# A change to a kernel

A Trainium2 kernel in raw Bass. Each change is traced through the code before it is run; then its result is given, and at the end why.

## The inputs

The reference program's inputs, by name, type and shape:

~~~text
x: float32 [1250, 1024]
src: int32 [20000]
dst: int32 [20000]
edge_type_8: int32 [20000]
L0_gnn_rms_w: float32 [1024]
L0_gnn_W_down: float32 [1024, 256]
L0_gnn_Wl: float32 [256, 256]
L0_gnn_Wr: float32 [256, 256]
L0_gnn_att: float32 [4, 64]
L0_gnn_W_up: float32 [256, 1024]
L1_gnn_W: float32 [1024, 1024]
L1_gnn_a: float32 [1, 2048]
L2_gnn_weight: float32 [8, 1024, 1024]
L2_gnn_root: float32 [1024, 1024]
L2_gnn_bias: float32 [1024]
L2_gnn_w_gate: float32 [2048, 1024]
L2_gnn_b_gate: float32 [1024]
L3_gnn_W: float32 [1024, 1024]
L3_gnn_b: float32 [1024]
~~~

## The kernel

This version passes the check below. Parts that the changes do not touch are left out, as marked.

~~~python
import concourse.bass as bass
from concourse import mybir
from contextlib import ExitStack
F32 = mybir.dt.float32
F32R = mybir.dt.float32r
F16 = mybir.dt.float16
I32 = mybir.dt.int32
ALU = mybir.AluOpType
ACT = mybir.ActivationFunctionType
AX = mybir.AxisListType
P = 128
N = 1250
D = 1024
E = 20000
NT = -(-N // P)
NP = NT * P
# ... lines 17 to 20 left out
HID, H, DH = 256, 4, 64
HK = HID // P
EP = 125
EC = E // EP
G = 4
# ... lines 26 to 34 left out
FAR = 1.0e30
# ... lines 36 to 42 left out
    def sem(self, name):
        self.sems.append(self.nc.alloc_semaphore(name))
        return self.sems[-1]
# ... lines 46 to 48 left out
class Count:
    def __init__(self, sem):
        self.sem, self.n = sem, 0
    def up(self, instruction, by=1):
        instruction.then_inc(self.sem, by)
        self.n += by
        return self.n
class LayerNormRelu:
    def __init__(self, ctx, nc, tag, ps, src_tiles=None):
        def sem(name):
            return ctx.sem(f"{tag}_{name}")
        def sb(name, shape, dt):
            return ctx.enter_context(nc.sbuf_tensor(f"{tag}_{name}", shape, dt))
        self.nc, self.ps = nc, ps
# ... lines 63 to 71 left out
    def turn(self, pe, ident, b):
        pe.wait_ge(self.h_ready, b + 1)
        for half in range(2):
            if b >= 2:
                pe.wait_ge(self.lo_ready, 2 * (b - 2) + half + 1)
            for k in range(4):
                last = self.nc.tensor.transpose(self.ps[2 * (b % 2) + half][:, k * P:(k + 1) * P],
                                                self.h[:, b % 2, (4 * half + k) * P:(4 * half + k + 1) * P], ident)
            last.then_inc(self.turned, 1)
    def part_hi(self, act, b):
        for half in range(2):
# ... lines 83 to 85 left out
            self.nc.scalar.activation(self.hi[:, b % 2, 4 * half:4 * half + 4, :].rearrange("p k n -> p (k n)"),
                                      self.ps[2 * (b % 2) + half][:, :], ACT.Copy).then_inc(self.hi_ready, 1)
    def part_lo(self, dve, b):
        for half in range(2):
            dve.wait_ge(self.hi_ready, 2 * b + half + 1)
            self.nc.vector.tensor_tensor(self.lo[:, b % 2, 4 * half:4 * half + 4, :].rearrange("p k n -> p (k n)"),
                                         self.ps[2 * (b % 2) + half][:, :],
                                         self.hi[:, b % 2, 4 * half:4 * half + 4, :].rearrange("p k n -> p (k n)").bitcast(F32),
                                         ALU.subtract).then_inc(self.lo_ready, 1)
# ... lines 95 to 108 left out
class Norm:
# ... lines 110 to 121 left out
    def vector(self, dve):
# ... lines 123 to 126 left out
        self.nc.vector.scalar_tensor_tensor(out=self.shift[:, :], in0=self.mv[:, :, 0], scalar=-1.0, in1=self.rstd[:, :],
                                            op0=ALU.mult, op1=ALU.mult).then_inc(self.s_ready, 1)
# ... lines 129 to 132 left out
def act_h(nc, act, ln, X, s, b):
    if b >= 2:
        act.wait_ge(ln.turned, 2 * (b - 2) + 2)
    nc.scalar.activation(ln.h[:, b % 2, :], X[:, b, :], ACT.Relu, bias=s.shift[:, b:b + 1],
                         scale=s.rstd[:, b:b + 1]).then_inc(ln.h_ready, 1)
class Weights:
    def __init__(self, ctx, nc, tag, dram, width=D, slots=4):
        def sem(name):
            return ctx.sem(f"{tag}_{name}")
# ... lines 142 to 148 left out
    def load(self, sp, ks=range(KD)):
# ... lines 150 to 153 left out
    def part_hi(self, act, k):
        act.wait_ge(self.loaded[k % self.slots], 16 * (k // self.slots + 1))
        self.nc.scalar.activation(self.hi[:, k, :], self.stage[:, k % self.slots, :], ACT.Copy).then_inc(self.hi_out, 1)
    def part_lo(self, dve, k):
        dve.wait_ge(self.hi_out, k + 1)
        self.nc.vector.tensor_tensor(self.lo[:, k, :], self.stage[:, k % self.slots, :], self.hi[:, k, :].bitcast(F32),
                                     ALU.subtract).then_inc(self.lo_out, 1)
def row_broadcast(dram_row, width):
    return dram_row.rearrange("(a n) -> a n", a=1).to_broadcast([P, width])
def edge_phase(nc, a, t, cst, X, ps, keep, st):
    with Phase(nc) as ctx:
        def sb(name, shape, dt=F32):
            return ctx.enter_context(nc.sbuf_tensor("e_" + name, shape, dt))
        def sem(name):
            return ctx.sem("e_" + name)
        ident, tri, ones_w = cst["ident"], cst["tri"], cst["weigh"]
# ... lines 170 to 195 left out
        mult = [sb(f"mult{q}", [P, G]) for q in range(2)]
# ... lines 197 to 204 left out
        logit = sb("logit", [P, G, H])
        pay = [sb(f"pay{u}", [P, G, PAY]) for u in range(2)]
        s_x = [sem(f"x_in{i}") for i in range(NT)]
        s_w, s_edges, s_rms = sem("w_in"), sem("edges_in"), sem("rms_in")
# ... lines 209 to 217 left out
        s_chain, s_self, s_iota, s_selfidx = sem("v_chain"), sem("self_pay_ready"), sem("iota"), sem("self_idx_ready")
# ... lines 219 to 226 left out
        keep_xl, mult8, idx8 = keep["xl"], keep["mult8"], keep["idx8"]
        n_zero = [(pairs, NP * NP * PAY), (typed, R * NP * NP)]
# ... lines 229 to 241 left out
        def _(sp):
# ... lines 243 to 252 left out
            for j, w in enumerate(("L0_gnn_Wl", "L0_gnn_Wr")):
                sp.dma_start(wlr[:, :, j * HID:(j + 1) * HID], a[w].rearrange("(k p) n -> p k n", p=P)).then_inc(s_w, 16)
            sp.dma_start(att[:, :], row_broadcast(a["L0_gnn_att"].rearrange("h d -> (h d)"), HID)).then_inc(s_w, 16)
# ... lines 256 to 269 left out
            with nc.allow_non_contiguous_dma(reason="one row of the table per node"):
                for b in range(NT):
                    rows = pairs[b * P * (NP + 1):(b * P + P - 1) * (NP + 1) + 1:NP + 1, :]
# ... lines 273 to 277 left out
        def _(pool):
# ... lines 279 to 292 left out
            def put(i, u, first=False):
# ... lines 294 to 298 left out
                for j in range(G):
                    pool.indirect_dma_start(out=pairs[:, :], out_offset=bass.IndirectOffsetOnAxis(ap=pair_idx[u % 2][:, j:j + 1], axis=0),
                                            in_=pay[u % 2][:, j, :], in_offset=None, compute_op=ALU.add).then_inc(s_put, 16)
# ... lines 302 to 316 left out
        def _(act):
            for k in range(KD):
                act.wait_ge(s_rms_done, k + 1)
                nc.scalar.activation(wd.hi[:, k, :], wd.stage[:, k % wd.slots, :], ACT.Copy).then_inc(wd.hi_out, 1)
# ... lines 321 to 324 left out
            for b in range(-1, NT + 3):
                if b == 1:
                    act.wait_ge(s_w, 48)
                    nc.scalar.activation(wlr_hi[:, :, :], wlr[:, :, :], ACT.Copy).then_inc(s_wl_hi, 1)
# ... lines 329 to 336 left out
                if 0 <= b - 2 < NT:
# ... lines 338 to 342 left out
                    nc.scalar.activation(xd[:, c % 2, :], ps[(4, 7)[c % 2]][:, 0:HID], ACT.Copy, scale=rrms[:, c:c + 1]).then_inc(s_xd, 1)
# ... lines 344 to 346 left out
                    nc.scalar.activation(xd_hi[:, c % 2, :, :].rearrange("p k n -> p (k n)"), ps[5][:, 0:HID], ACT.Copy).then_inc(s_xdhi, 1)
                if 0 <= b - 3 < NT:
# ... lines 349 to 354 left out
                    nc.scalar.activation(xlr[:, c % XB, :].rearrange("p (t n) -> p t n", t=2)[:, :, 0:HID],
                                         ps[6][:, :].rearrange("p (t n) -> p t n", t=2), ACT.Copy).then_inc(s_xl, 1)
            def keys_out(n, q):
                act.wait_ge(s_krow, n + 1)
                act.wait_ge(s_eq, n + 1)
                nc.scalar.activation(krow[q][:, :], ps[q][:, :], ACT.Copy).then_inc(s_krow_out, 1)
            nc.scalar.sem_inc(s_krow_out, 2)
            with act.Fori(0, CH // U) as i:
                for u in range(U):
# ... lines 364 to 367 left out
                    nc.scalar.activation(gv[u % 2][:, :, :], gl[u][:, :, 0:HID], ACT.Relu, scale=0.8).then_inc(s_relu, 1)
        @block.vector
        def _(dve):
            chain = Count(s_chain)
            def link(ins):
                chain.up(ins)
                dve.wait_ge(s_chain, chain.n)
# ... lines 375 to 377 left out
            for k in range(KD):
                dve.wait_ge(wd.loaded[k % wd.slots], 16 * (k // wd.slots + 1))
                nc.vector.tensor_scalar(wd.stage[:, k % wd.slots, :], wd.stage[:, k % wd.slots, :], rms[:, k:k + 1], None, ALU.mult).then_inc(s_rms_done, 1)
# ... lines 381 to 392 left out
            dve.wait_ge(s_w, 48)
            link(nc.vector.tensor_scalar(att[:, :], att[:, :], -1.0, None, ALU.mult))
            link(nc.vector.tensor_scalar(att2[:, :], att[:, :], 0.2, None, ALU.mult))
            def self_loops(c):
# ... lines 397 to 401 left out
                link(nc.vector.tensor_tensor(sw[:, :, :], both[:, :, 0:HID], att2[:, :].unsqueeze(1).to_broadcast([P, 2, HID]), ALU.mult))
                nc.vector.tensor_reduce(both[:, :, HID:HL], sw[:, :, :].rearrange("p t (h d) -> p t h d", d=DH), axis=AX.X, op=ALU.add).then_inc(s_lin, 1)
                nc.vector.tensor_copy(keep_xl[:, c, :, 0:DH], xl_.rearrange("p (h d) -> p h d", d=DH)).then_inc(s_xa, 1)
                link(nc.vector.tensor_tensor(sg[:, :], xl_, xr_, ALU.add))
                link(nc.vector.scalar_tensor_tensor(out=sv[:, :], in0=sg[:, :], scalar=0.2, in1=sg[:, :], op0=ALU.mult, op1=ALU.max))
                dve.wait_ge(s_lin, c + 1)
                link(nc.vector.tensor_tensor(sw[:, 0, :], sv[:, :], att[:, :], ALU.mult))
                nc.vector.tensor_reduce(self_pay[:, c, 1:PAY], sw[:, 0, :].rearrange("p (h d) -> p h d", d=DH), axis=AX.X, op=ALU.add).then_inc(s_self, 1)
            link(nc.vector.memset(keep_xl[:, :, :, DH:DH + 2], 1.0))
            link(nc.vector.memset(self_pay[:, :, 0:1], 1.0))
            for b in range(NT + 4):
                if b < NT:
                    dve.wait_ge(s_ss, b + 1)
                    nc.vector.tensor_scalar(meansq[:, b:b + 1], sumsq[:, b:b + 1], 1.0 / D, 1e-6, ALU.mult, ALU.add).then_inc(s_ms, 1)
# ... lines 416 to 418 left out
                if b == 1:
                    dve.wait_ge(s_wl_hi, 1)
                    nc.vector.tensor_tensor(wlr_lo[:, :, :], wlr[:, :, :], wlr_hi[:, :, :].bitcast(F32), ALU.subtract).then_inc(s_wl_lo, 1)
                    dve.wait_ge(s_iota, 2)
                    link(nc.vector.tensor_copy(node_f[:, :], node_i[:, :]))
                    link(nc.vector.tensor_scalar(node_f[:, :], node_f[:, :], float(NP + 1), None, ALU.mult))
                    nc.vector.tensor_copy(self_idx[:, :], node_f[:, :]).then_inc(s_selfidx, 1)
                    link(nc.vector.tensor_copy(slot[:, :], slot_i[:, :]))
                    link(nc.vector.tensor_scalar(live[:, :], slot[:, 0:1], float(EP), None, ALU.is_lt))
                    link(nc.vector.tensor_scalar(spill[0][:, :], slot[:, :], float(NP * NP), None, ALU.add))
                    link(nc.vector.tensor_scalar(spill[1][:, :], slot[:, :], float(R * NP * NP), None, ALU.add))
                    dve.wait_ge(s_edges, 48)
                    link(nc.vector.scalar_tensor_tensor(out=key[0][:, 0:EC], in0=dst[:, 0:EC], scalar=float(NP), in1=src[:, 0:EC], op0=ALU.mult, op1=ALU.add))
                    link(nc.vector.scalar_tensor_tensor(out=key[1][:, 0:EC], in0=typ[:, :], scalar=float(NP), in1=src[:, 0:EC], op0=ALU.mult, op1=ALU.add))
                    link(nc.vector.scalar_tensor_tensor(out=key[1][:, 0:EC], in0=key[1][:, 0:EC], scalar=float(NP), in1=dst[:, 0:EC], op0=ALU.mult, op1=ALU.add))
                    for q in range(2):
# ... lines 435 to 437 left out
                        link(nc.vector.tensor_tensor(r3, k3, sp_all, ALU.subtract))
                        link(nc.vector.tensor_scalar(rel[q][:, :], rel[q][:, :], live[:, 0:1], None, ALU.mult))
                        link(nc.vector.tensor_tensor(k3, r3, sp_all, ALU.add))
# ... lines 441 to 444 left out
                if 0 <= b - 2 < NT:
                    c = b - 2
                    dve.wait_ge(s_xdhi, c + 1)
                    nc.vector.tensor_tensor(xd_lo[:, c % 2, :, :].rearrange("p k n -> p (k n)"), ps[5][:, 0:HID],
                                            xd_hi[:, c % 2, :, :].rearrange("p k n -> p (k n)").bitcast(F32), ALU.subtract).then_inc(s_xdlo, 1)
# ... lines 450 to 456 left out
            def chunk(i, u, at):
                steps = [0]
                def step(ins):
                    ins.then_inc(s_chain, 1)
                    steps[0] += 1
                    dve.wait_ge(s_chain, at + steps[0])
# ... lines 463 to 471 left out
                nc.vector.tensor_tensor(gl[u][:, :, :], gl[u][:, :, :], gr[u][:, :, :], ALU.add).then_inc(s_sum, 1)
                for q in range(2):
# ... lines 474 to 479 left out
                    nc.vector.tensor_tensor(eqd[q][:, :, :], diagonal, tri[:, :].unsqueeze(1).to_broadcast([P, G, P]), ALU.mult).then_inc(s_eq, 1)
# ... lines 481 to 484 left out
                def rows(q):
                    dve.wait_ge(s_mult, 2 * n + q + 3)
                    m = mult[q][:, :] if q == 0 else mult8[:, cols]
                    step(nc.vector.tensor_copy(m, ps[2 + q][:, 0:G]))
                    step(nc.vector.tensor_scalar(lead[q][:, :], m, LATER, None, ALU.is_lt))
                    step(nc.vector.tensor_tensor(row_f[q][:, :], lead[q][:, :], rel[q][:, cols], ALU.mult))
                    step(nc.vector.tensor_tensor(pair_idx[u % 2][:, :] if q == 0 else idx8[:, cols], row_f[q][:, :], spill[q][:, :], ALU.add))
# ... lines 492 to 494 left out
                step(nc.vector.tensor_tensor(gw, gv[u % 2][:, :, :], att[:, :].unsqueeze(1).to_broadcast([P, G, HID]), ALU.mult))
                step(nc.vector.tensor_reduce(logit[:, :, :], gw.rearrange("p g (h d) -> p g h d", d=DH), axis=AX.X, op=ALU.add))
                step(nc.vector.tensor_tensor(logit[:, :, :], logit[:, :, :], gl[u][:, :, HID:HL], ALU.add))
                nc.vector.sem_inc(s_free, 1)
                rows(1)
                step(nc.vector.tensor_tensor(pay[u % 2][:, :, 1:PAY], logit[:, :, :], mult[0][:, :].unsqueeze(2).to_broadcast([P, G, H]), ALU.mult))
                step(nc.vector.tensor_copy(pay[u % 2][:, :, 0:1], mult[0][:, :].unsqueeze(2)))
# ... lines 502 to 509 left out
        def _(pe):
            pe.wait_ge(wd.lo_out, KD)
            for b in range(NT + 3):
                if b < NT:
                    ln.turn(pe, ident[:, :], b)
# ... lines 515 to 519 left out
                if 0 <= b - 2 < NT:
# ... lines 521 to 524 left out
                    for k in range(HK):
                        last = nc.tensor.transpose(ps[5][:, k * P:(k + 1) * P], xd[:, c % 2, k * P:(k + 1) * P], ident[:, :])
# ... lines 527 to 535 left out
                        for x_, w_, first, end in ((xd_hi, wlr_hi, k == 0, False), (xd_hi, wlr_lo, False, False), (xd_lo, wlr_hi, False, k == HK - 1)):
                            last = nc.tensor.matmul(ps[6][:, :], x_[:, c % 2, k, :], w_[:, k, :], start=first, stop=end)
                    last.then_inc(s_xlmm, 1)
            pe.wait_ge(ln.lo_ready, 2 * NT)
            nc.tensor.sem_inc(s_mult, 2)
            with pe.Fori(0, CH) as i:
                pe.wait_ge(s_keys, i + 1)
                for q in range(2):
                    pe.wait_ge(s_krow_out, 2 * i + 2)
                    for g in range(G):
                        last = nc.tensor.transpose(ps[q][:, g * P:(g + 1) * P],
                                                   kcol[q][:, g:g + 1].to_broadcast([P, P]), ident[:, :])
                    last.then_inc(s_krow, 1)
                for q in range(2):
                    pe.wait_ge(s_eq, 2 * i + q + 3)
                    for j in range(G):
                        for g in range(G):
                            nc.tensor.matmul(ps[2 + q][:, j:j + 1], eq[q][:, g, j * P:(j + 1) * P],
                                             ones_w[:, (1 if g < j else 0):(2 if g < j else 1)], start=(g == 0), stop=False)
                        last = nc.tensor.matmul(ps[2 + q][:, j:j + 1], eqd[q][:, j, :], ones_w[:, 2:3], start=False, stop=True)
                    last.then_inc(s_mult, 1)
def pair_phase(nc, a, t, cst, X, ps, keep, st):
    with Phase(nc) as ctx:
        def sb(name, shape, dt=F32):
            return ctx.enter_context(nc.sbuf_tensor("p_" + name, shape, dt))
        def sem(name):
            return ctx.sem("p_" + name)
        ident = cst["ident"]
        row = [sb(f"row{u}", [P, NP, PAY]) for u in range(2)]
# ... lines 565 to 572 stand in the diff
        agg = sb("agg", [P, HID])
        agg_hi, agg_lo = sb("agg_hi", [P, HK, P], F32R), sb("agg_lo", [P, HK, P], F32R)
        wu, wu_hi, wu_lo = sb("wu", [P, HK, D]), sb("wu_hi", [P, HK, D], F32R), sb("wu_lo", [P, HK, D], F32R)
        s_row = [sem("row_in0"), sem("row_in1")]
# ... lines 577 to 583 stand in the diff
        s_norm, s_aggT, s_ahi, s_alo, s_up, s_xadd = (sem(n) for n in (
            "agg_normed", "agg_turned", "agg_hi_out", "agg_lo_out", "up_done", "x_added"))
        rows_dram, counts, typed = t["pairs"], t["counts"], t["typed"]
        keep_xl, mult8, idx8 = keep["xl"], keep["mult8"], keep["idx8"]
        block = ctx.enter_context(nc.Block())
# ... lines 589 to 596 stand in the diff
                if b >= 1:
                    sp.wait_ge(s_cnt, b)
                    sp.dma_start(counts[(b - 1) * P:b * P, :], cnt[(b - 1) % 2][:, :]).then_inc(s_cntout[(b - 1) % 2], 16)
            sp.wait_ge(s_cnt, NT)
            sp.dma_start(counts[(NT - 1) * P:NT * P, :], cnt[(NT - 1) % 2][:, :]).then_inc(s_cntout[(NT - 1) % 2], 16)
            for u in range(2):
                sp.wait_ge(s_cntout[u], 16 * (NT // 2))
        @block.gpsimd
        def _(pool):
            for n in range(NT * H):
# ... lines 607 to 613 stand in the diff
                    pool.wait_ge(s_lg, n + 1)
                    nc.gpsimd.sem_inc(s_row_free, 1)
        @block.vector
        def _(dve):
            chain = Count(s_chain)
            def link(ins):
                chain.up(ins)
                dve.wait_ge(s_chain, chain.n)
            def up_add(b):
                dve.wait_ge(s_up, b + 1)
                for n in range(2):
                    last = nc.vector.tensor_tensor(X[:, b, n * HALF:(n + 1) * HALF], X[:, b, n * HALF:(n + 1) * HALF], ps[6 + n][:, :], ALU.add)
                last.then_inc(s_xadd, 1)
                dve.wait_ge(s_xadd, b + 1)
# ... lines 628 to 634 stand in the diff
                                        iden[:, :].unsqueeze(2).to_broadcast([P, H, DH]), ALU.mult).then_inc(s_norm, 1)
# ... lines 636 to 652 stand in the diff
            def mask(n):
                b, h = n // H, n % H
                dve.wait_ge(s_lg, n + 1)
# ... lines 656 to 694 stand in the diff
                    act.wait_ge(s_up, b)
                nc.scalar.activation(agg_hi[:, :, :].rearrange("p k n -> p (k n)"), ps[5][:, 0:HID], ACT.Copy).then_inc(s_ahi, 1)
            def count(b):
                u = b % 2
# ... lines 699 to 714 stand in the diff
                if b + 1 < NT:
                    count(b + 1)
                for h in range(H):
                    n = b * H + h
                    act.wait_ge(s_neg, n + 1)
                    nc.scalar.activation(lg[:, n % LG, :], lg[:, n % LG, :], ACT.Exp, bias=neg[:, b, h:h + 1]).then_inc(s_exp, 1)
                    if h == 0 and b + 1 < NT:
# ... lines 722 to 734 stand in the diff
                for k in range(HK):
                    last = nc.tensor.transpose(ps[5][:, k * P:(k + 1) * P], agg[:, k * P:(k + 1) * P], ident[:, :])
                last.then_inc(s_aggT, 1)
                pe.wait_ge(s_alo, b + 1)
                if b >= 1:
                    pe.wait_ge(s_xadd, b)
                for k in range(HK):
                    for x_, w_, first, end in ((agg_hi, wu_hi, k == 0, False), (agg_hi, wu_lo, False, False), (agg_lo, wu_hi, False, k == HK - 1)):
                        for n in range(2):
# ... lines 744 to 771 stand in the diff
def product_phase(nc, a, t, cst, X, ps, st, tag, weight, finish, new_norm=True):
    with Phase(nc) as ctx:
        ln = LayerNormRelu(ctx, nc, tag, ps)
        if new_norm:
            st.begin(ctx, tag + "s")
        w = Weights(ctx, nc, tag + "w", weight)
        done = ctx.sem(tag + "_read")
        f = finish(ctx, ln, done)
        block = ctx.enter_context(nc.Block())
        @block.sync
        def _(sp):
            w.load(sp)
            f.sync(sp)
        @block.gpsimd
        def _(pool):
            f.gpsimd(pool)
        @block.scalar
        def _(act):
            if new_norm:
                st.scalar(act)
            f.before_h(act, 0)
            act_h(nc, act, ln, X, st, 0)
            for b in range(NT + 1):
                if b + 1 < NT:
                    f.before_h(act, b + 1)
                    act_h(nc, act, ln, X, st, b + 1)
                if b < NT:
                    if b == 0:
                        for k in range(KD):
                            w.part_hi(act, k)
                            if k == 1:
# ... lines 803 to 823 left out
        def _(pe):
            ln.turn(pe, cst["ident"][:, :], 0)
            for b in range(NT):
                if b + 1 < NT:
                    ln.turn(pe, cst["ident"][:, :], b + 1)
# ... lines 829 to 833 left out
        self.nc, self.ln, self.done, self.ps, self.X = nc, ln, done, ps, X
# ... lines 835 to 851 left out
def attention_phase(nc, a, t, cst, X, ps, st, h1, al, ar, keep):
    a_row = a["L1_gnn_a"].rearrange("a n -> (a n)")
    class F(Finish):
        def make(self, ctx):
            def sem(name):
                return ctx.sem("a_" + name)
            self.vec = ctx.enter_context(nc.sbuf_tensor("a_vec", [P, 2 * D], F32))
            self.prod = ctx.enter_context(nc.sbuf_tensor("a_prod", [P, D], F32))
            self.vec_in, self.chain, self.typed = sem("vec_in"), sem("v_chain"), sem("typed_put")
# ... lines 861 to 864 left out
        def scalar(self, act, b):
            act.wait_ge(self.ln.used, b + 1)
            for n in range(2):
                last = nc.scalar.activation(h1[:, b, n * HALF:(n + 1) * HALF], self.bank(b, n)[:, :], ACT.Copy)
            last.then_inc(self.done, 1)
        def vector(self, dve, b):
# ... lines 871 to 873 left out
            for j, out in enumerate((al, ar)):
                if 2 * b + j > 0:
                    dve.wait_ge(self.chain, 2 * b + j)
                nc.vector.tensor_tensor_reduce(out=self.prod[:, :], in0=h1[:, b, :], in1=self.vec[:, j * D:(j + 1) * D], scale=1.0, scalar=0.0,
                                               op0=ALU.mult, op1=ALU.add, accum_out=out[:, b:b + 1]).then_inc(self.chain, 1)
# ... lines 879 to 881 left out
def typed_puts(nc, pool, t, keep, done, chunks):
    for i, c in enumerate(chunks):
        if i >= 1:
            pool.wait_ge(done, 16 * G * i)
        for e in range(c * G, (c + 1) * G):
            pool.indirect_dma_start(out=t["typed"][:, :], out_offset=bass.IndirectOffsetOnAxis(ap=keep["idx8"][:, e:e + 1], axis=0),
                                    in_=keep["mult8"][:, e:e + 1], in_offset=None, compute_op=ALU.add).then_inc(done, 16)
    pool.wait_ge(done, 16 * G * len(chunks))
def neighbour_phase(nc, a, t, cst, X, ps, st, h1, al, ar, dinv, keep):
    with Phase(nc) as ctx:
        def sb(name, shape, dt=F32):
            return ctx.enter_context(nc.sbuf_tensor("q_" + name, shape, dt))
        def sem(name):
            return ctx.sem("q_" + name)
        ident, ones = cst["ident"], cst["ones"]
# ... lines 897 to 902 left out
        al_row = sb("al_row", [P, NP])
# ... lines 904 to 911 left out
        s_chain, s_u, s_ex, s_pr = sem("v_chain"), sem("u_ready"), sem("ex_ready"), sem("p_ready")
        s_phi, s_plo, s_hhi, s_hlo = sem("p_hi_out"), sem("p_lo_out"), sem("h1_hi_out"), sem("h1_lo_out")
        s_agg, s_neg, s_en, s_x, s_out = sem("agg_done"), sem("neg_ready"), sem("exp_ready"), sem("x_ready"), sem("x_out")
# ... lines 915 to 938 left out
        def _(act):
            for c in range(3):
                n = min(4, NT - 4 * c)
                act.wait_ge(s_row, c + 1)
                nc.scalar.activation(al_row[:, 4 * c * P:(4 * c + n) * P], ps[c][:, 0:n * P], ACT.Copy).then_inc(s_rowout, 1)
            def exp_u(b):
# ... lines 945 to 947 left out
                nc.scalar.activation(whole[:, :, :], p[:, b % CB, :, :], ACT.Copy).then_inc(s_whole, 1)
# ... lines 949 to 951 left out
                nc.scalar.activation(ex[:, b % 2, :, :], u2[:, b % 2, :, :], ACT.Exp, scale=-1.0).then_inc(s_ex, 1)
            def p_part(b):
# ... lines 954 to 956 left out
                nc.scalar.activation(p_hi[:, b % 2, :, :], p[:, b % CB, :, :], ACT.Copy).then_inc(s_phi, 1)
            nc.scalar.activation(h1_hi[:, 0, :], h1[:, 0, :], ACT.Copy).then_inc(s_hhi, 1)
            exp_u(0)
            nc.scalar.activation(h1_hi[:, 1, :], h1[:, 1, :], ACT.Copy).then_inc(s_hhi, 1)
            p_part(0)
            for k in range(2, 5):
                nc.scalar.activation(h1_hi[:, k, :], h1[:, k, :], ACT.Copy).then_inc(s_hhi, 1)
            exp_u(1)
            for k in range(5, NT):
                nc.scalar.activation(h1_hi[:, k, :], h1[:, k, :], ACT.Copy).then_inc(s_hhi, 1)
            for b in range(NT + 1):
# ... lines 968 to 971 left out
                if b >= 1:
                    act.wait_ge(s_neg, b)
                    nc.scalar.activation(neg[:, (b - 1) % 2, :], neg[:, (b - 1) % 2, :], ACT.Exp).then_inc(s_en, 1)
# ... lines 975 to 977 left out
        def _(dve):
            chain = Count(s_chain)
            def link(ins):
                chain.up(ins)
                dve.wait_ge(s_chain, chain.n)
            def leaky(b):
                link(nc.vector.tensor_tensor(u1[:, :, :], al_row[:, b * P:(b + 1) * P].unsqueeze(1).to_broadcast([P, NT, P]),
                                             ar[:, :].unsqueeze(2).to_broadcast([P, NT, P]), ALU.add))
                if b >= 2:
                    dve.wait_ge(s_ex, b - 1)
                nc.vector.scalar_tensor_tensor(out=u2[:, b % 2, :, :], in0=u1[:, :, :], scalar=0.1, in1=u1[:, :, :], op0=ALU.mult, op1=ALU.max).then_inc(s_u, 1)
                dve.wait_ge(s_u, b + 1)
                dve.wait_ge(s_whole, b + 1)
                nc.vector.tensor_tensor(p[:, b % CB, b, :], p[:, b % CB, b, :], ident[:, :], ALU.subtract).then_inc(s_off, 1)
            def weigh(b):
                dve.wait_ge(s_ex, b + 1)
                dve.wait_ge(s_off, b + 1)
                nc.vector.tensor_tensor(p[:, b % CB, :, :], p[:, b % CB, :, :], ex[:, b % 2, :, :], ALU.mult).then_inc(s_pr, 1)
            def p_part(b):
                dve.wait_ge(s_phi, b + 1)
                nc.vector.tensor_tensor(p_lo[:, b % 2, :, :], p[:, b % CB, :, :], p_hi[:, b % 2, :, :].bitcast(F32), ALU.subtract).then_inc(s_plo, 1)
            def h1_part(k):
                dve.wait_ge(s_hhi, k + 1)
                nc.vector.tensor_tensor(h1_lo[:, k, :], h1[:, k, :], h1_hi[:, k, :].bitcast(F32), ALU.subtract).then_inc(s_hlo, 1)
            def start(b):
# ... lines 1003 to 1007 left out
                for n in range(2):
                    last = nc.vector.tensor_scalar(neg[:, b % 2, n * HALF:(n + 1) * HALF], ps[2 * (b % 2) + n][:, :], irs[:, b:b + 1], 0.0, ALU.mult, ALU.min)
                last.then_inc(s_neg, 1)
                for n in range(2):
                    last = nc.vector.tensor_scalar(pos[:, n * HALF:(n + 1) * HALF], ps[2 * (b % 2) + n][:, :], irs[:, b:b + 1], 0.0, ALU.mult, ALU.max)
                last.then_inc(s_bank, 1)
            def end(b):
                dve.wait_ge(s_bank, b + 1)
                link(nc.vector.tensor_tensor(X[:, b, :], X[:, b, :], pos[:, :], ALU.add))
                dve.wait_ge(s_en, b + 1)
                nc.vector.scalar_tensor_tensor(out=X[:, b, :], in0=neg[:, b % 2, :], scalar=-1.0, in1=X[:, b, :], op0=ALU.add, op1=ALU.add).then_inc(s_x, 1)
# ... lines 1019 to 1023 left out
            weigh(0)
# ... lines 1025 to 1031 left out
            for b in range(NT + 1):
                if b + 1 < NT:
                    weigh(b + 1)
# ... lines 1035 to 1044 left out
        def _(pe):
            for c in range(3):
                for k in range(min(4, NT - 4 * c)):
                    last = nc.tensor.transpose(ps[c][:, k * P:(k + 1) * P], al[:, 4 * c + k:4 * c + k + 1].to_broadcast([P, P]), ident[:, :])
# ... lines 1049 to 1073 left out
def gate_x_phase(nc, a, t, cst, X, ps, st, h16):
    class F(Finish):
        def make(self, ctx):
            def sem(name):
                return ctx.sem("g_" + name)
# ... lines 1079 to 1094 left out
        def gpsimd(self, pool):
            for b in range(NT):
# ... lines 1097 to 1099 left out
                nc.gpsimd.tensor_tensor(h16[:, 1, b, :], self.ln.h[:, b % 2, :], h16[:, 0, b, :], ALU.subtract).then_inc(self.h_lo, 1)
# ... lines 1101 to 1104 left out
        def vector(self, dve, b):
# ... lines 1106 to 1110 left out
            for n in range(2):
                last = nc.vector.tensor_tensor(self.z[:, b % 2, n * HALF:(n + 1) * HALF], self.bank(b, n)[:, :], self.bias[:, n * HALF:(n + 1) * HALF], ALU.add)
            last.then_inc(self.done, 1)
    product_phase(nc, a, t, cst, X, ps, st, "g2", a["L2_gnn_w_gate"][D:2 * D, :], lambda ctx, ln, done: F(nc, ctx, ln, done, ps, X))
def root_phase(nc, a, t, cst, X, ps, st):
    class F(Finish):
# ... lines 1117 to 1121 left out
        def vector(self, dve, b):
# ... lines 1123 to 1125 left out
            for n in range(2):
                last = nc.vector.tensor_tensor(X[:, b, n * HALF:(n + 1) * HALF], self.bank(b, n)[:, :], self.bias[:, n * HALF:(n + 1) * HALF], ALU.add)
# ... lines 1128 to 1131 left out
def relation_phase(nc, a, t, cst, X, ps, h16):
    with Phase(nc) as ctx:
        def sb(name, shape, dt=F32):
            return ctx.enter_context(nc.sbuf_tensor("r_" + name, shape, dt))
        def sem(name):
            return ctx.sem("r_" + name)
# ... lines 1138 to 1144 left out
        cnt = [sb(f"cnt{u}", [P, 4]) for u in range(2)]
# ... lines 1146 to 1148 left out
        s_whi, s_wlo, s_wfree = sem("w_hi_out"), sem("w_lo_out"), sem("w_used")
        s_sum, s_shi, s_slo = sem("sums_done"), sem("s_hi_out"), sem("s_lo_out")
        s_cnt, s_inv, s_chain = sem("cnt_done"), sem("inv_ready"), sem("v_chain")
# ... lines 1152 to 1154 left out
        table = t["typed"][0:R * NP * NP, :].rearrange("(r k p n) w -> r p k (n w)", r=R, p=P, n=NP)
# ... lines 1156 to 1172 left out
        def _(sp):
            def load(r, k, wait=True):
                if wait:
                    sp.wait_ge(s_wlo, r * KD + (k - 1))
# ... lines 1177 to 1184 left out
        def _(act):
            def body(r, first):
                for c in range(NC):
                    c0, cw = DCH[c]
                    for k in range(KD):
# ... lines 1190 to 1193 left out
                        nc.scalar.activation(s_hi[:, k, 0:cw], ps[g % AB][:, 0:cw], ACT.Copy).then_inc(s_shi, 1)
                        if c == 0:
# ... lines 1196 to 1198 left out
                            nc.scalar.activation(w_hi[:, k, :], stage[:, k % 2, :], ACT.Copy).then_inc(s_whi, 1)
# ... lines 1200 to 1204 left out
        def _(dve):
            def body(r, first):
                for c in range(NC):
                    c0, cw = DCH[c]
                    for k in range(KD):
                        g = c * KD + k
                        dve.wait_ge(s_shi, r * (NC * KD) + (g + 1))
                        nc.vector.tensor_tensor(s_lo[:, k, 0:cw], ps[g % AB][:, 0:cw], s_hi[:, k, 0:cw].bitcast(F32), ALU.subtract).then_inc(s_slo, 1)
                        if c == 0:
                            dve.wait_ge(s_whi, r * KD + (k + 1))
                            nc.vector.tensor_tensor(w_lo[:, k, :], stage[:, k % 2, :], w_hi[:, k, :].bitcast(F32), ALU.subtract).then_inc(s_wlo, 1)
# ... lines 1216 to 1218 left out
                    nc.vector.tensor_scalar_max(cnt[u][:, 0:m], ps[3][:, 4 * u:4 * u + m], 1.0).then_inc(s_chain, 1)
                    dve.wait_ge(s_chain, r * (2 * NC) + (2 * c + 1))
                    nc.vector.reciprocal(cnt[u][:, 0:m], cnt[u][:, 0:m]).then_inc(s_chain, 1)
                    dve.wait_ge(s_chain, r * (2 * NC) + (2 * c + 2))
                    nc.vector.sem_inc(s_inv, 1)
                    for i in range(m):
# ... lines 1225 to 1227 left out
                        for n in range(2):
                            last = nc.vector.scalar_tensor_tensor(out=X[0:rows, b, n * HALF:(n + 1) * HALF], in0=ps[4 + 2 * (b % 2) + n][0:rows, :],
                                                                  scalar=cnt[u][0:rows, i:i + 1], in1=X[0:rows, b, n * HALF:(n + 1) * HALF], op0=ALU.mult, op1=ALU.add)
# ... lines 1231 to 1236 left out
        def _(pe):
            def sums(r, c, par, first):
# ... lines 1239 to 1250 left out
                if not (first and c < 1):
                    pe.wait_ge(s_inv, r * NC + c)
# ... lines 1253 to 1259 left out
            def products(r, c, first):
                c0, cw = DCH[c]
                for i in range(-(-cw // P)):
# ... lines 1263 to 1266 left out
                    for k in range(KD):
                        if i == 0:
                            pe.wait_ge(s_slo, r * (NC * KD) + (c * KD + k + 1))
                            if c == 0:
                                pe.wait_ge(s_wlo, r * KD + (k + 1))
# ... lines 1272 to 1289 left out
def gate_phase(nc, a, t, cst, X, ps, st):
    with Phase(nc) as ctx:
        def sb(name, shape, dt=F32):
            return ctx.enter_context(nc.sbuf_tensor("z_" + name, shape, dt))
        def sem(name):
            return ctx.sem("z_" + name)
# ... lines 1296 to 1300 left out
        s_turn, s_hi, s_lo, s_mm, s_th, s_z, s_x, s_out = (sem(n) for n in (
            "turned", "hi_out", "lo_out", "product_done", "tanh_ready", "z_ready", "x_ready", "x_out"))
        s_chain = sem("v_chain")
# ... lines 1304 to 1317 left out
        def _(act):
            for b in range(NT):
# ... lines 1320 to 1322 left out
                for n in range(2):
                    if b == 0:
                        w.part_hi(act, n)
                    act.wait_ge(s_turn, 2 * b + n + 1)
                    if b >= 2 and n == 0:
                        act.wait_ge(s_mm, b - 1)
                    nc.scalar.activation(hi[:, b % 2, 4 * n:4 * n + 4, :].rearrange("p k n -> p (k n)"), ps[2 * (b % 2) + n][:, :], ACT.Copy).then_inc(s_hi, 1)
# ... lines 1330 to 1333 left out
        def _(dve):
            chain = Count(s_chain)
            def link(ins_):
                chain.up(ins_)
                dve.wait_ge(s_chain, chain.n)
            def lows(b):
                for n in range(2):
                    dve.wait_ge(s_hi, 2 * b + n + 1)
                    nc.vector.tensor_tensor(lo[:, b % 2, 4 * n:4 * n + 4, :].rearrange("p k n -> p (k n)"), ps[2 * (b % 2) + n][:, :],
                                            hi[:, b % 2, 4 * n:4 * n + 4, :].rearrange("p k n -> p (k n)").bitcast(F32), ALU.subtract).then_inc(s_lo, 1)
            for b in range(NT + 1):
# ... lines 1345 to 1352 left out
                if b >= 1:
# ... lines 1354 to 1362 left out
                    dve.wait_ge(s_chain, chain.n)
# ... lines 1364 to 1368 left out
                    nc.vector.tensor_tensor(X[:, c, :], x2, th[:, u, :], ALU.add).then_inc(s_x, 1)
# ... lines 1370 to 1372 left out
        def _(pe):
            def turn(b):
                for n in range(2):
# ... lines 1376 to 1378 left out
                        last = nc.tensor.transpose(ps[2 * (b % 2) + n][:, k * P:(k + 1) * P], X[:, b, (4 * n + k) * P:(4 * n + k + 1) * P], cst["ident"][:, :])
                    last.then_inc(s_turn, 1)
# ... lines 1381 to 1395 left out
def linear_phase(nc, a, t, cst, X, ps, st, dinv):
    with Phase(nc) as ctx:
        def sb(name, shape, dt=F32):
            return ctx.enter_context(nc.sbuf_tensor("l_" + name, shape, dt))
        def sem(name):
            return ctx.sem("l_" + name)
# ... lines 1402 to 1407 left out
        s_turn, s_hi, s_lo, s_done, s_chain = sem("w_turned"), sem("w_hi_out"), sem("w_lo_out"), sem("read"), sem("v_chain")
# ... lines 1409 to 1415 left out
        def _(act):
# ... lines 1417 to 1419 left out
            for g in range(2 * KD):
# ... lines 1421 to 1423 left out
                act.wait_ge(s_turn, g + 1)
                nc.scalar.activation(w_hi[:, 4 * n:4 * n + 4, o * P:(o + 1) * P], ps[4 + g % 4][:, :].rearrange("p (k n) -> p k n", n=P), ACT.Copy).then_inc(s_hi, 1)
# ... lines 1426 to 1431 left out
        def _(dve):
            st.vector(dve)
            for g in range(2 * KD):
# ... lines 1435 to 1438 left out
                nc.vector.tensor_tensor(w_lo[:, 4 * n:4 * n + 4, o * P:(o + 1) * P], ps[4 + g % 4][:, :].rearrange("p (k n) -> p k n", n=P),
                                        w_hi[:, 4 * n:4 * n + 4, o * P:(o + 1) * P].bitcast(F32), ALU.subtract).then_inc(s_lo, 1)
            dve.wait_ge(s_bias, 16)
            for b in range(NT + 1):
                if 1 <= b < NT:
                    ln.part_lo(dve, b)
                if b >= 1:
# ... lines 1446 to 1452 left out
                    nc.vector.tensor_scalar(X[:, c, :], X[:, c, :], dinv[:, c:c + 1], None, ALU.mult).then_inc(s_chain, 1)
            dve.wait_ge(s_chain, NT)
        @block.tensor
        def _(pe):
            ln.turn(pe, cst["ident"][:, :], 0)
            ln.turn(pe, cst["ident"][:, :], 1)
            for g in range(2 * KD):
# ... lines 1460 to 1464 left out
                    last = nc.tensor.transpose(ps[4 + g % 4][:, k * P:(k + 1) * P], stage[:, o, (4 * n + k) * P:(4 * n + k + 1) * P], cst["ident"][:, :])
                last.then_inc(s_turn, 1)
# ... lines 1467 to 1473 left out
def spread_phase(nc, a, t, cst, X, ps, dinv, out):
    with Phase(nc) as ctx:
        def sb(name, shape, dt=F32):
            return ctx.enter_context(nc.sbuf_tensor("f_" + name, shape, dt))
        def sem(name):
            return ctx.sem("f_" + name)
# ... lines 1480 to 1491 left out
        def _(act):
            for k in range(NT):
                nc.scalar.activation(y_hi[:, k, :], X[:, k, :], ACT.Copy).then_inc(s_hi, 1)
# ... lines 1495 to 1508 left out
        def _(dve):
            for k in range(NT):
                dve.wait_ge(s_hi, k + 1)
                nc.vector.tensor_tensor(y_lo[:, k, :], X[:, k, :], y_hi[:, k, :].bitcast(F32), ALU.subtract).then_inc(s_lo, 1)
# ... lines 1513 to 1537 left out
def constants(nc, cst):
    with Phase(nc) as ctx:
# ... lines 1540 to 1542 left out
        def _(pool):
            nc.gpsimd.memset(cst["ident"][:, :], 0.0).then_inc(s_set, 1)
# ... lines 1545 to 1567 left out
        def sb(name, shape, dt=F32):
            return ctx.enter_context(nc.sbuf_tensor(name, shape, dt))
        ps = [ctx.enter_context(nc.psum_tensor(f"bank{i}", [P, HALF], F32)) for i in range(8)]
        cst = {"ident": sb("ident", [P, P]), "tri": sb("tri", [P, P], F16), "weigh": sb("weigh", [P, 4], F16),
               "ones": sb("ones", [P, 2]), "ones16": sb("ones16", [P, 2], F16)}
# ... lines 1573 to 1611 left out
~~~

## The check

Each version is built for the chip and then run in the instruction-level simulator with its race detector on. The run must end, and the outputs must be finite and agree with the reference within bounds. A version can fail by a data race, a semaphore race, a deadlock, NaN or inf, wrong values, a read of memory that it has not written, or a refusal by the build. The simulator fills memory that was never written with NaN and refuses most reads of bytes that still belong to an earlier tile.

## Change 1, to the kernel above

~~~diff
--- before.py
+++ after.py
@@ -565,8 +565,10 @@
         cnt = [sb(f"cnt{u}", [P, NP]) for u in range(2)]
         off = [sb(f"off{u}", [P, NP]) for u in range(2)]
         least, ninv = sb("least", [P, NP]), [sb(f"ninv{u}", [P, NP]) for u in range(2)]
-        LG = 3
-        lg, pc = sb("lg", [P, LG, NP]), sb("pc", [P, 2, NP])
+        lnc = sb("lnc", [P, NP])
+        LG = 4
+        lg = sb("lg", [P, LG, NP])
+        TB = 3
         top, neg = sb("top", [P, NT, H]), sb("neg", [P, NT, H])
         pT = sb("pT", [P, 2, NT, P])
         den, iden = sb("den", [P, H]), sb("iden", [P, H])
@@ -577,7 +579,7 @@
         s_w, s_whi, s_wlo = sem("wu_in"), sem("wu_hi_out"), sem("wu_lo_out")
         s_cnt, s_cntout = sem("cnt_ready"), [sem("cnt_out0"), sem("cnt_out1")]
         s_row_free = sem("row_read")
-        s_chain, s_top, s_neg, s_exp, s_pc = sem("v_chain"), sem("top_ready"), sem("neg_ready"), sem("exp_ready"), sem("pc_ready")
+        s_chain, s_neg, s_exp = sem("v_chain"), sem("neg_ready"), sem("exp_ready")
         s_turn, s_pT, s_head = sem("p_turned"), sem("pT_ready"), sem("head_done")
         s_lnout = sem("ln_out")
         s_least, s_guess, s_inv, s_lg = sem("least_ready"), sem("guess_ready"), sem("ninv_ready"), sem("lg_ready")
@@ -589,8 +591,9 @@
         CUTS = [(0, 4), (4, 4), (8, 2)]
         @block.sync
         def _(sp):
-            sp.dma_start(wu[:, :, :], a["L0_gnn_W_up"].rearrange("(k p) n -> p k n", p=P)).then_inc(s_w, 16)
             for b in range(NT):
+                if b == 1:
+                    sp.dma_start(wu[:, :, :], a["L0_gnn_W_up"].rearrange("(k p) n -> p k n", p=P)).then_inc(s_w, 16)
                 if b >= 2:
                     sp.wait_ge(s_row_free, b - 1)
                 sp.dma_start(row[b % 2][:, :, :], rows_dram[b * P * NP:(b + 1) * P * NP, :].rearrange("(p n) w -> p n w", p=P)).then_inc(s_row[b % 2], 16)
@@ -607,7 +610,7 @@
                 b, h = n // H, n % H
                 pool.wait_ge(s_inv, b + 1)
                 if n >= LG:
-                    pool.wait_ge(s_pc, n - LG + 1)
+                    pool.wait_ge(s_turn, 3 * (n - LG + 1))
                 ins = nc.gpsimd.tensor_tensor(lg[:, n % LG, :].unsqueeze(2), row[b % 2][:, :, 1 + h:2 + h], ninv[b % 2][:, :].unsqueeze(2), ALU.mult)
                 ins.then_inc(s_lg, 1)
                 if h == H - 1:
@@ -628,7 +631,7 @@
                 st.tile(X, b, link)
             def finish(b):
                 dve.wait_ge(s_head, H * (b + 1))
-                sums = ps[4][:, 0:H * (DH + 2)].rearrange("p (h d) -> p h d", d=DH + 2)
+                sums = ps[(4, 3)[b % 2]][:, 0:H * (DH + 2)].rearrange("p (h d) -> p h d", d=DH + 2)
                 link(nc.vector.tensor_scalar_add(den[:, :].unsqueeze(2), sums[:, :, DH:DH + 1], 1e-16))
                 link(nc.vector.reciprocal(iden[:, :], den[:, :]))
                 nc.vector.tensor_tensor(agg[:, :].rearrange("p (h d) -> p h d", d=DH), sums[:, :, 0:DH],
@@ -636,17 +639,16 @@
                 dve.wait_ge(s_ahi, b + 1)
                 nc.vector.tensor_tensor(agg_lo[:, :, :].rearrange("p k n -> p (k n)"), ps[5][:, 0:HID],
                                         agg_hi[:, :, :].rearrange("p k n -> p (k n)").bitcast(F32), ALU.subtract).then_inc(s_alo, 1)
-            dve.wait_ge(s_whi, 1)
-            nc.vector.tensor_tensor(wu_lo[:, :, :], wu[:, :, :], wu_hi[:, :, :].bitcast(F32), ALU.subtract).then_inc(s_wlo, 1)
             def least_one(b):
                 u = b % 2
                 dve.wait_ge(s_cnt, b + 1)
-                nc.vector.tensor_scalar(off[u][:, :], cnt[u][:, :], 0.5, -FAR, ALU.is_lt, ALU.mult)
+                link(nc.vector.tensor_scalar(off[u][:, :], cnt[u][:, :], 0.5, -FAR, ALU.is_lt, ALU.mult))
                 link(nc.vector.tensor_scalar_max(least[:, :], cnt[u][:, :], 1.0))
                 nc.vector.sem_inc(s_least, 1)
             def invert(b):
                 u = b % 2
                 dve.wait_ge(s_guess, b + 1)
+                link(nc.vector.tensor_tensor(off[u][:, :], off[u][:, :], lnc[:, :], ALU.add))
                 link(nc.vector.tensor_tensor(least[:, :], least[:, :], ninv[u][:, :], ALU.mult))
                 nc.vector.scalar_tensor_tensor(out=ninv[u][:, :], in0=least[:, :], scalar=-2.0, in1=ninv[u][:, :],
                                                op0=ALU.add, op1=ALU.mult).then_inc(s_inv, 1)
@@ -656,39 +658,34 @@
                 link(nc.vector.tensor_tensor_reduce(out=lg[:, n % LG, :], in0=lg[:, n % LG, :], in1=off[b % 2][:, :], scale=1.0, scalar=-2.0 * FAR,
                                                     op0=ALU.add, op1=ALU.max, accum_out=top[:, b, h:h + 1]))
                 nc.vector.tensor_scalar(neg[:, b, h:h + 1], top[:, b, h:h + 1], -1.0, None, ALU.mult).then_inc(s_neg, 1)
-            def weigh(n):
-                dve.wait_ge(s_exp, n + 1)
-                if n >= 2:
-                    dve.wait_ge(s_turn, 3 * (n - 1))
-                nc.vector.tensor_tensor(pc[:, n % 2, :], lg[:, n % LG, :], cnt[n // H % 2][:, :], ALU.mult).then_inc(s_pc, 1)
             least_one(0)
             invert(0)
-            mask(0)
             for n in range(NT * H):
-                if n % H == 0 and n // H + 1 < NT:
-                    least_one(n // H + 1)
-                if n % H == 1 and n // H + 1 < NT:
-                    invert(n // H + 1)
-                if n + 1 < NT * H:
-                    mask(n + 1)
-                weigh(n)
-                if n % H == 1 and n > H:
-                    finish(n // H - 1)
-                if n % H == 3 and n > H:
-                    up_add(n // H - 1)
+                b, h = n // H, n % H
+                mask(n)
+                if n == 3:
+                    dve.wait_ge(s_whi, 1)
+                    nc.vector.tensor_tensor(wu_lo[:, :, :], wu[:, :, :], wu_hi[:, :, :].bitcast(F32), ALU.subtract).then_inc(s_wlo, 1)
+                if h == 0 and b + 1 < NT:
+                    least_one(b + 1)
+                if h == 1 and b + 1 < NT:
+                    invert(b + 1)
+                if h == 2 and b >= 1:
+                    finish(b - 1)
+                if h == 1 and b >= 2:
+                    up_add(b - 2)
+            up_add(NT - 2)
             finish(NT - 1)
             up_add(NT - 1)
             dve.wait_ge(s_xadd, NT)
         @block.scalar
         def _(act):
-            act.wait_ge(s_w, 16)
-            nc.scalar.activation(wu_hi[:, :, :], wu[:, :, :], ACT.Copy).then_inc(s_whi, 1)
             def evac(n):
                 for c, (k0, kn) in enumerate(CUTS):
                     act.wait_ge(s_turn, 3 * n + c + 1)
                     if n >= 2 and c == 0:
                         act.wait_ge(s_head, n - 1)
-                    nc.scalar.activation(pT[:, n % 2, k0:k0 + kn, :].rearrange("p k n -> p (k n)"), ps[(3 * n + c) % 4][:, 0:kn * P], ACT.Copy).then_inc(s_pT, 1)
+                    nc.scalar.activation(pT[:, n % 2, k0:k0 + kn, :].rearrange("p k n -> p (k n)"), ps[c][:, 0:kn * P], ACT.Copy).then_inc(s_pT, 1)
             def agg_hi_out(b):
                 act.wait_ge(s_aggT, b + 1)
                 if b >= 1:
@@ -699,16 +696,18 @@
                 act.wait_ge(s_row[u], 16 * (b // 2 + 1))
                 if b >= 2:
                     act.wait_ge(s_cntout[u], 16 * (b // 2))
-                    act.wait_ge(s_pc, H * (b - 1))
+                    act.wait_ge(s_least, b - 1)
                 nc.scalar.activation(cnt[u][:, :].unsqueeze(2), row[u][:, :, 0:1], ACT.Copy).then_inc(s_cnt, 1)
             def guess(b):
                 u = b % 2
                 act.wait_ge(s_least, b + 1)
+                if b >= 1:
+                    act.wait_ge(s_inv, b)
+                nc.scalar.activation(lnc[:, :], least[:, :], ACT.Ln).then_inc(s_lnout, 1)
+                act.wait_ge(s_lnout, b + 1)
                 if b >= 2:
                     act.wait_ge(s_lg, H * (b - 1))
-                nc.scalar.activation(ninv[u][:, :], least[:, :], ACT.Ln).then_inc(s_lnout, 1)
-                act.wait_ge(s_lnout, b + 1)
-                nc.scalar.activation(ninv[u][:, :], ninv[u][:, :], ACT.Exp, scale=-1.0).then_inc(s_guess, 1)
+                nc.scalar.activation(ninv[u][:, :], lnc[:, :], ACT.Exp, scale=-1.0).then_inc(s_guess, 1)
             count(0)
             guess(0)
             for b in range(NT):
@@ -722,13 +721,18 @@
                         guess(b + 1)
                     if n >= 1:
                         evac(n - 1)
-                    if h == 1 and b >= 1:
+                    if n == 1:
+                        act.wait_ge(s_w, 16)
+                        nc.scalar.activation(wu_hi[:, :, :], wu[:, :, :], ACT.Copy).then_inc(s_whi, 1)
+                    if h == 3 and b >= 1:
                         agg_hi_out(b - 1)
             evac(NT * H - 1)
             agg_hi_out(NT - 1)
         @block.tensor
         def _(pe):
             def turn_up(b):
+                if b == 0:
+                    pe.wait_ge(s_wlo, 1)
                 pe.wait_ge(s_norm, b + 1)
                 if b >= 1:
                     pe.wait_ge(s_alo, b)
@@ -744,28 +748,27 @@
                             last = nc.tensor.matmul(ps[6 + n][:, :], x_[:, k, :], w_[:, k, n * HALF:(n + 1) * HALF], start=first, stop=end)
                 last.then_inc(s_up, 1)
             def turn_p(n):
-                pe.wait_ge(s_pc, n + 1)
+                pe.wait_ge(s_exp, n + 1)
                 for c, (k0, kn) in enumerate(CUTS):
                     g = 3 * n + c
-                    if g >= 4:
-                        pe.wait_ge(s_pT, g - 3)
+                    if g >= TB:
+                        pe.wait_ge(s_pT, g - TB + 1)
                     for k in range(kn):
-                        last = nc.tensor.transpose(ps[g % 4][:, k * P:(k + 1) * P], pc[:, n % 2, (k0 + k) * P:(k0 + k + 1) * P], ident[:, :])
+                        last = nc.tensor.transpose(ps[g % TB][:, k * P:(k + 1) * P], lg[:, n % LG, (k0 + k) * P:(k0 + k + 1) * P], ident[:, :])
                     last.then_inc(s_turn, 1)
             def weigh(n):
                 b, h = n // H, n % H
                 pe.wait_ge(s_pT, 3 * n + 3)
-                if h == 0 and b >= 1:
-                    pe.wait_ge(s_norm, b)
+                if h == 0 and b >= 2:
+                    pe.wait_ge(s_norm, b - 1)
                 for k in range(NT):
-                    last = nc.tensor.matmul(ps[4][:, h * (DH + 2):(h + 1) * (DH + 2)], pT[:, n % 2, k, :], keep_xl[:, k, h, :], start=(k == 0), stop=(k == NT - 1))
+                    last = nc.tensor.matmul(ps[(4, 3)[b % 2]][:, h * (DH + 2):(h + 1) * (DH + 2)], pT[:, n % 2, k, :], keep_xl[:, k, h, :], start=(k == 0), stop=(k == NT - 1))
                 last.then_inc(s_head, 1)
-            pe.wait_ge(s_wlo, 1)
             for n in range(NT * H):
                 turn_p(n)
                 if n >= 1:
                     weigh(n - 1)
-                    if n % H == 1 and n > H:
+                    if n % H == 3 and n > H:
                         turn_up(n // H - 1)
             weigh(NT * H - 1)
             turn_up(NT - 1)
~~~

### Trace

1. The hunks, in order.
 - Allocations: `pc` [P,2,NP] goes; `lnc` [P,NP] comes; `LG` goes 3 to 4; `TB = 3`.
 - Semaphores `s_top` and `s_pc` go.
 - SP: the `wu` load moves to trip b=1.
 - Pool: the slot wait of `lg` becomes `s_turn >= 3*(n-LG+1)`.
 - `finish`: its sums are read from bank 4 or 3 by parity of b.
 - DVE: the `wu_lo` split moves to n=3. `least_one` links its first op, `invert` adds `lnc` to `off`, and `weigh` is removed. The main loop is reordered: `mask(n)` first, `finish(b-1)` at h=2, `up_add(b-2)` at h=1.
 - ACT: `wu_hi` moves to n=1. `evac` reads `ps[c]`. `count` waits on `s_least`, `guess` writes `lnc`, and `agg_hi_out(b-1)` moves from h=1 to h=3.
 - PE: `turn_p` reads `lg` and rotates three banks. `weigh` alternates banks 4 and 3. `turn_up(b-1)` moves from h=1 to h=3, and the `s_wlo` wait moves inside it.

2. Space. NP = 1280, so one fp32 row is 5120 bytes. `pc` gives back 10240; `lnc` takes 5120 and the fourth `lg` slot 5120. The net change is zero.

3. Arithmetic. `off` becomes (-1e30 or 0) plus ln(max(cnt,1)). `mask` adds it to `lg` and takes the max, and Exp with bias `neg` gives cnt·exp(logit − top). That is what the removed product with `cnt` supplied. Where cnt is 0, the term is Exp of about −1e30, which is 0. No NaN path is visible.

4. Does `lnc` get overwritten while it is read? `guess(b)` for b≥1 waits `s_inv >= b`. `s_inv` reaches b at the end of `invert(b-1)`, whose read of `lnc` is linked before it. The ACT read by Exp is ordered by `s_lnout` before and `s_guess` after. `least` is rewritten by `invert(b)` only after `s_guess`, which follows the Ln. Closed.

5. Is `cnt[u]` reused safely? `count(2)` waits `s_least >= 1` and `s_cntout[0] >= 16`. `least_one(0)` links both reads of `cnt[0]` before its `sem_inc`. The other reader, `weigh` on DVE, is gone. Closed.

6. `lg` slots. Pool n=4 writes slot 0 after `s_turn >= 3`, which is all three transposes of head 0. At n=39 the wait is 108 = 3·36, head 35, the same slot 3. Exp in place waits `s_neg`, and PE waits `s_exp >= n+1`. Closed.

7. Banks. `turn_p(n)`, part c, uses bank c, since g%3 = c, and waits `s_pT >= 3n+c-2`, the evacuation of that bank for head n−1. `evac` reads `ps[c]`. The tile sums are in bank 4 for even b and bank 3 for odd b. `weigh(8)` (b=2) waits `s_norm >= 1`, after DVE read bank 4. Bank 3 is no longer in the rotation. Closed.

8. Start-up. SP issues row0, then at b=1 `wu` and row1, then waits `s_cnt >= 1`. ACT does `count(0)`, and `guess(0)` waits `s_least >= 1`. DVE gives it in `least_one(0)`, then `invert(0)` raises `s_inv` to 1. Pool writes heads 0 to 3 with no slot wait. DVE `mask(0)` then `least_one(1)` waits `s_cnt >= 2`, which ACT's `count(1)` gives before h=0. `guess(1)` waits `s_least >= 2`, `s_inv >= 1`: both come. ACT at n=1 waits `s_w`, issued by SP without condition, and raises `s_whi`. DVE at n=3, after `mask(3)`, waits `s_whi >= 1`; ACT reaches n=1 with only `s_neg >= 2`, and its `evac(0)` needs only `turn_p(0)`. `wu_lo` completes.

9. Tile b=1. ACT `count(2)` needs row2, so `s_row_free >= 1`; Pool gives it after head 3. DVE n=4: `mask(4)`, `least_one(2)`, which waits `s_cnt >= 3`, given by `count(2)`. ACT n=4: Exp, `guess(2)`, `evac(3)`, so `s_pT` = 12. PE: `turn_p(4)`, `weigh(3)`, so `s_head` = 4. DVE n=5: `mask(5)`, `invert(2)`; `up_add` needs b≥2 and is skipped. DVE n=6: `mask(6)`, so `s_neg` = 7. Then h=2 and b=1, so `finish(0)` runs inside this trip.

10. What does `finish(0)` wait for? First `s_head >= 4`, which is met. It writes `agg` and raises `s_norm` to 1. Then, still in `finish`, comes `dve.wait_ge(s_ahi, b + 1)`, so `s_ahi >= 1`, before the `agg_lo` subtract. DVE stops here until ACT has run `agg_hi_out(0)`. `mask(7)` is the first call of trip n=7, behind this wait in the DVE stream.

11. Who raises `s_ahi`? Only `agg_hi_out`, called on ACT under `if h == 3 and b >= 1`, so for tile 0 at n=7. Ahead of it in the same trip stands `act.wait_ge(s_neg, n + 1)`, so `s_neg >= 8`. `s_neg` is raised only in `mask`, once per head, and eight needs `mask(7)`. DVE cannot reach `mask(7)` until `s_ahi >= 1`. That is a cycle: DVE waits for ACT, ACT waits for DVE.

12. Does PE offer a way around? `agg_hi_out(0)` first waits `s_aggT >= 1`, from `turn_up(0)`. PE calls it under `n % H == 3 and n > H`, so at n=7, after `turn_p(7)`, which waits `s_exp >= 8`. The eighth Exp on ACT is behind the same `s_neg >= 8`. So there is a second cycle through PE. At n=6 PE has done `turn_p(6)` and `weigh(5)`, then waits in `turn_p(7)`. Values at the stop: `s_neg` 7, `s_exp` 7, `s_head` 6, `s_norm` 1, `s_aggT` 0, `s_ahi` 0.

13. Is the old order different in this respect? There `mask(n + 1)` ran before `finish` at h=1, so at n=5 DVE had given `s_neg` = 7, and ACT and PE did their part at n=5 as well, needing only 6. The new code removed the one-head lead and placed `finish` one head earlier (h=2) than its two partners (h=3). The counts confirm the cycle.

14. Remaining places. `up_add(b-2)` at h=1 waits `s_up >= b-1`. PE's `turn_up(b-2)` sits at h=3 of the previous tile, so this would come if `finish` did. The tail, `up_add(NT-2)` then `finish(NT-1)`, has partners whose waits need no further mask.

15. Weighing. Steps 2 to 9 leave no race, unwritten read or refusal ahead of n=6. The cycle of steps 10 to 12 depends only on program order and semaphore counts, so every schedule meets it at tile 1. The forecast is a hang in the pair phase, with DVE on `s_ahi >= 1`, ACT on `s_neg >= 8` and PE on `s_exp >= 8`.

Verdict before the run: it deadlocks (chance of passing: 2 in 100).

### Result

The version deadlocked.

~~~text
DeadlockException: Deadlock detected!
simulate(): machine quiescent with 16 timeline(s) still parked — deadlock:
  core 0 I-2664: parked on SemWait { wait: SyncWait { sync_type: semaphore, id: 108, ant_name: Some("p_row_read"), wait_mode: sem_ge_imm, wait_value: Some(3), wait_reg: None }, receive_overhead_ns: 0 }
  core 0 I-2728: parked on SemWait { wait: SyncWait { sync_type: semaphore, id: 112, ant_name: Some("p_p_turned"), wait_mode: sem_ge_imm, wait_value: Some(24), wait_reg: None }, receive_overhead_ns: 35 }
  core 0 I-2904: parked on SemWait { wait: SyncWait { sync_type: semaphore, id: 122, ant_name: Some("p_agg_hi_out"), wait_mode: sem_ge_imm, wait_value: Some(1), wait_reg: None }, receive_overhead_ns: 7 }
[cut]
~~~

## Trying a fix

Steps 10 to 12 found it: `p_agg_hi_out` at 1 is DVE in `finish(0)`. `p_p_turned` at 24 is Pool's head 11 wanting `turn_p(7)`; `p_row_read` at 3 is SP at b=4. The rest is cut. `finish` must follow `mask(7)`, at its partners' h=3.

~~~diff
--- before.py
+++ after.py
@@ -671,5 +671,5 @@
                 if h == 1 and b + 1 < NT:
                     invert(b + 1)
-                if h == 2 and b >= 1:
+                if h == 3 and b >= 1:
                     finish(b - 1)
                 if h == 1 and b >= 2:
~~~

At n=7, `mask(7)` now raises `s_neg` to 8 before `finish(0)` waits, so ACT and PE reach `agg_hi_out(0)` and `turn_up(0)`. `up_add(b-2)` still precedes `turn_up(b-1)`, whose `s_xadd` wait needs it. `weigh(8)` needs `s_norm` 1, now raised at n=7, still in time. No space or count changes. The remaining risk is a value error or race that the hang hid, in `lnc` or the alternating banks; the recount shows none. Chance of passing: 90 in 100.

The patched version passed the check.

The run confirms that the pair phase ends and that the outputs agree within bounds, with no reported race; the patched version was not run on a chip. The patch cures the fault and gives up only the early place of `finish`, one head. "`finish` must follow `mask(7)`" is too strong: calling `turn_up(b-1)` and `agg_hi_out(b-1)` at h=2 instead would also break the cycle by the counts, though no run tested that.

## Why change 1 failed

Each engine takes its stream in order, so a wait cannot be met by a signal that needs work issued behind that wait on the same engine. Before the change, `mask(n + 1)` ran a head ahead of `finish`, and all partners stood at h=1. A chip would hang too (not run): the Trainium skill's page on debugging hangs names unsatisfiable semaphore waits as a cause.

The trace in hindsight. The forecast of the trace was right. Steps 10 and 11 decided it, and step 12 added the second cycle through PE. Its final counts fit the stop: seven heads turned make `s_turn` 21. The message confirms the DVE wait; the ACT and PE waits come from the code. The patched version leaves the ordering of steps 4 to 7 as it was, and its pass supports those closings in the simulator. The "three transposes" of step 6 are three groups, ten transposes in all by `CUTS`; the count of 3 in `s_turn` and the closing hold.

To carry over. When a software pipeline is reordered across in-order engines, take each wait, also those inside a helper, find the signal that meets it, and check that nothing up to that signal in the partner's stream, directly or through a third engine, needs work that the waiting engine issues only after the wait.
